# Pairing of the key, value and receptance projection matmuls on the tensor engine, with a new region order and matching semaphore counts

A Trainium2 kernel in raw Bass, reviewed for correctness before it was run.

## The reference

~~~python
import numpy as np
import jax
import jax.numpy as jnp
def _softmax(x, axis=-1):
    return jax.nn.softmax(x, axis=axis)
def _gelu(x):
    return jax.nn.gelu(x, approximate=True)
def _silu(x):
    return jax.nn.silu(x)
def _sigmoid(x):
    return jax.nn.sigmoid(x)
def _layernorm(x, axis=-1, eps=1e-05):
    m = jnp.mean(x, axis=axis, keepdims=True)
    v = jnp.var(x, axis=axis, keepdims=True)
    return (x - m) / jnp.sqrt(v + eps)
def _scatter_add(tgt, idx, src, axis=0):
    return tgt.at[idx].add(src)
def _segment_sum(src, seg, n):
    return jax.ops.segment_sum(src, seg, n)
kernel_name = 'mk_vit_tower_d1_tok_img768_r4_ff21cc'
def setup_inputs(seed: int=0):
    np.random.seed(seed)
    _w = jnp.asarray
    def _rec_inputs():
        import jax
        import jax.numpy as jnp
        _rk = jax.random.key(seed)
        x = 7.57192e-06 + 1.00007 * jax.random.normal(jax.random.fold_in(_rk, 1), (32, 3, 96, 96), jnp.float32)
        return x
    x = _rec_inputs()
    def _L0_tok_setup():
        import jax, jax.numpy as jnp
        import numpy as np
        PATCH = 16
        def _shift2d(x, shift):
            l, r, t, b = shift
            H, W = (x.shape[2], x.shape[3])
            xp = jnp.pad(x, ((0, 0), (0, 0), (max(t, 0), max(b, 0)), (max(l, 0), max(r, 0))))
            h0 = max(-t, 0)
            w0 = max(-l, 0)
            return xp[:, :, h0:h0 + H, w0:w0 + W]
        key = jax.random.key(seed)
        k1, k2 = jax.random.split(key)
        B, C, H, W = (64, 3, 224, 224)
        dim = 192
        patch_dim = PATCH * PATCH * 5 * C
        x = jax.random.normal(k1, (B, C, H, W), dtype=jnp.float32)
        ln_weight = jnp.ones((patch_dim,), dtype=jnp.float32)
        ln_bias = jnp.zeros((patch_dim,), dtype=jnp.float32)
        proj_weight = jax.random.normal(k2, (dim, patch_dim), dtype=jnp.float32) * patch_dim ** (-0.5)
        proj_bias = jnp.zeros((dim,), dtype=jnp.float32)
        return {'x': x, 'ln_weight': ln_weight, 'ln_bias': ln_bias, 'proj_weight': proj_weight, 'proj_bias': proj_bias}
    _L0_tok_all = _L0_tok_setup()
    _L0_tok_in = {k: v for k, v in _L0_tok_all.items() if k in ('ln_weight', 'ln_bias', 'proj_weight', 'proj_bias')}
    del _L0_tok_all
    def _L0_attn_setup():
        import jax, jax.numpy as jnp
        import numpy as np
        B, T, C = (16, 512, 192)
        def _wkv(k, v, w, u):
            Bb, Tt, Cc = k.shape
            def step(carry, kv):
                num, den, mx = carry
                kt, vt = kv
                m_out = jnp.maximum(mx, kt + u)
                e1 = jnp.exp(mx - m_out)
                e2 = jnp.exp(kt + u - m_out)
                out = (e1 * num + e2 * vt) / (e1 * den + e2)
                m_new = jnp.maximum(mx + w, kt)
                e1s = jnp.exp(mx + w - m_new)
                e2s = jnp.exp(kt - m_new)
                return ((e1s * num + e2s * vt, e1s * den + e2s, m_new), out)
            init = (jnp.zeros((Bb, Cc), k.dtype), jnp.zeros((Bb, Cc), k.dtype), jnp.full((Bb, Cc), -1e+38, k.dtype))
            _, outs = jax.lax.scan(step, init, (jnp.swapaxes(k, 0, 1), jnp.swapaxes(v, 0, 1)))
            return jnp.swapaxes(outs, 0, 1)
        key = jax.random.key(seed)
        ks = jax.random.split(key, 10)
        s = 0.02
        return {'x': jax.random.normal(ks[0], (B, T, C), dtype=jnp.float32), 'time_decay': jax.random.normal(ks[1], (C,), dtype=jnp.float32) * 0.5, 'time_first': jax.random.normal(ks[2], (C,), dtype=jnp.float32) * 0.5, 'mix_k': jax.random.uniform(ks[3], (C,), dtype=jnp.float32), 'mix_v': jax.random.uniform(ks[4], (C,), dtype=jnp.float32), 'mix_r': jax.random.uniform(ks[5], (C,), dtype=jnp.float32), 'Wk': jax.random.normal(ks[6], (C, C), dtype=jnp.float32) * s, 'Wv': jax.random.normal(ks[7], (C, C), dtype=jnp.float32) * s, 'Wr': jax.random.normal(ks[8], (C, C), dtype=jnp.float32) * s, 'Wo': jax.random.normal(ks[9], (C, C), dtype=jnp.float32) * s}
    _L0_attn_all = _L0_attn_setup()
    _L0_attn_in = {k: v for k, v in _L0_attn_all.items() if k in ('time_decay', 'time_first', 'mix_k', 'mix_v', 'mix_r', 'Wk', 'Wv', 'Wr', 'Wo')}
    del _L0_attn_all
    def _L0_ffn_setup():
        import math
        import jax, jax.numpy as jnp
        import numpy as np
        B, L, D = (8, 1024, 192)
        E = 16
        TOP_K = 2
        F_EXP = 4 * D
        F_SH = F_EXP * 2 // 4
        key = jax.random.key(seed)
        ks = jax.random.split(key, 8)
        s = lambda fan_in: 1.0 / math.sqrt(fan_in)
        return {'hidden_states': jax.random.normal(ks[0], (B, L, D), jnp.float32), 'gate_weight': jax.random.uniform(ks[1], (E, D), jnp.float32, -s(D), s(D)), 'Wg': jax.random.uniform(ks[2], (E, F_EXP, D), jnp.float32, -s(D), s(D)), 'Wu': jax.random.uniform(ks[3], (E, F_EXP, D), jnp.float32, -s(D), s(D)), 'Wd': jax.random.uniform(ks[4], (E, D, F_EXP), jnp.float32, -s(F_EXP), s(F_EXP)), 'Ws_g': jax.random.uniform(ks[5], (F_SH, D), jnp.float32, -s(D), s(D)), 'Ws_u': jax.random.uniform(ks[6], (F_SH, D), jnp.float32, -s(D), s(D)), 'Ws_d': jax.random.uniform(ks[7], (D, F_SH), jnp.float32, -s(F_SH), s(F_SH))}
    _L0_ffn_all = _L0_ffn_setup()
    _L0_ffn_in = {k: v for k, v in _L0_ffn_all.items() if k in ('gate_weight', 'Wg', 'Wu', 'Wd', 'Ws_g', 'Ws_u', 'Ws_d')}
    del _L0_ffn_all
    return {'x': x, 'L0_tok_ln_weight': _L0_tok_in['ln_weight'], 'L0_tok_ln_bias': _L0_tok_in['ln_bias'], 'L0_tok_proj_weight': _L0_tok_in['proj_weight'], 'L0_tok_proj_bias': _L0_tok_in['proj_bias'], 'L0_attn_time_decay': _L0_attn_in['time_decay'], 'L0_attn_time_first': _L0_attn_in['time_first'], 'L0_attn_mix_k': _L0_attn_in['mix_k'], 'L0_attn_mix_v': _L0_attn_in['mix_v'], 'L0_attn_mix_r': _L0_attn_in['mix_r'], 'L0_attn_Wk': _L0_attn_in['Wk'], 'L0_attn_Wv': _L0_attn_in['Wv'], 'L0_attn_Wr': _L0_attn_in['Wr'], 'L0_attn_Wo': _L0_attn_in['Wo'], 'L0_ffn_gate_weight': _L0_ffn_in['gate_weight'], 'L0_ffn_Wg': _L0_ffn_in['Wg'], 'L0_ffn_Wu': _L0_ffn_in['Wu'], 'L0_ffn_Wd': _L0_ffn_in['Wd'], 'L0_ffn_Ws_g': _L0_ffn_in['Ws_g'], 'L0_ffn_Ws_u': _L0_ffn_in['Ws_u'], 'L0_ffn_Ws_d': _L0_ffn_in['Ws_d']}
def reference(x, L0_tok_ln_weight, L0_tok_ln_bias, L0_tok_proj_weight, L0_tok_proj_bias, L0_attn_time_decay, L0_attn_time_first, L0_attn_mix_k, L0_attn_mix_v, L0_attn_mix_r, L0_attn_Wk, L0_attn_Wv, L0_attn_Wr, L0_attn_Wo, L0_ffn_gate_weight, L0_ffn_Wg, L0_ffn_Wu, L0_ffn_Wd, L0_ffn_Ws_g, L0_ffn_Ws_u, L0_ffn_Ws_d):
    import jax
    import jax.numpy as jnp
    def _L0_tok_ref(x, ln_weight, ln_bias, proj_weight, proj_bias):
        import jax, jax.numpy as jnp
        import numpy as np
        PATCH = 16
        def _shift2d(x, shift):
            l, r, t, b = shift
            H, W = (x.shape[2], x.shape[3])
            xp = jnp.pad(x, ((0, 0), (0, 0), (max(t, 0), max(b, 0)), (max(l, 0), max(r, 0))))
            h0 = max(-t, 0)
            w0 = max(-l, 0)
            return xp[:, :, h0:h0 + H, w0:w0 + W]
        shifts = ((1, -1, 0, 0), (-1, 1, 0, 0), (0, 0, 1, -1), (0, 0, -1, 1))
        xc = jnp.concatenate([x] + [_shift2d(x, s) for s in shifts], axis=1)
        B, C5, H, W = xc.shape
        p = PATCH
        h, w = (H // p, W // p)
        t = xc.reshape(B, C5, h, p, w, p)
        t = t.transpose(0, 2, 4, 3, 5, 1).reshape(B, h * w, p * p * C5)
        mu = jnp.mean(t, axis=-1, keepdims=True)
        var = jnp.mean(jnp.square(t - mu), axis=-1, keepdims=True)
        tn = (t - mu) * jax.lax.rsqrt(var + 1e-05) * ln_weight + ln_bias
        return jnp.einsum('bnk,dk->bnd', tn, proj_weight) + proj_bias
    def _L0_attn_ref(x, time_decay, time_first, mix_k, mix_v, mix_r, Wk, Wv, Wr, Wo):
        import jax, jax.numpy as jnp
        import numpy as np
        B, T, C = (16, 512, 192)
        def _wkv(k, v, w, u):
            Bb, Tt, Cc = k.shape
            def step(carry, kv):
                num, den, mx = carry
                kt, vt = kv
                m_out = jnp.maximum(mx, kt + u)
                e1 = jnp.exp(mx - m_out)
                e2 = jnp.exp(kt + u - m_out)
                out = (e1 * num + e2 * vt) / (e1 * den + e2)
                m_new = jnp.maximum(mx + w, kt)
                e1s = jnp.exp(mx + w - m_new)
                e2s = jnp.exp(kt - m_new)
                return ((e1s * num + e2s * vt, e1s * den + e2s, m_new), out)
            init = (jnp.zeros((Bb, Cc), k.dtype), jnp.zeros((Bb, Cc), k.dtype), jnp.full((Bb, Cc), -1e+38, k.dtype))
            _, outs = jax.lax.scan(step, init, (jnp.swapaxes(k, 0, 1), jnp.swapaxes(v, 0, 1)))
            return jnp.swapaxes(outs, 0, 1)
        x_prev = jnp.pad(x, ((0, 0), (1, 0), (0, 0)))[:, :-1]
        k = jnp.einsum('btc,dc->btd', x * mix_k + x_prev * (1.0 - mix_k), Wk)
        v = jnp.einsum('btc,dc->btd', x * mix_v + x_prev * (1.0 - mix_v), Wv)
        r = jax.nn.sigmoid(jnp.einsum('btc,dc->btd', x * mix_r + x_prev * (1.0 - mix_r), Wr))
        w = -jnp.exp(time_decay)
        wkv = _wkv(k, v, w, time_first)
        return jnp.einsum('btc,dc->btd', r * wkv, Wo)
    def _L0_ffn_ref(hidden_states, gate_weight, Wg, Wu, Wd, Ws_g, Ws_u, Ws_d):
        import math
        import jax, jax.numpy as jnp
        import numpy as np
        B, L, D = (8, 1024, 192)
        E = 16
        TOP_K = 2
        F_EXP = 4 * D
        F_SH = F_EXP * 2 // 4
        b, l, d = hidden_states.shape
        n = b * l
        x = hidden_states.reshape(n, d)
        scores = jax.nn.sigmoid(x @ gate_weight.T)
        capacity = math.ceil(n / E * TOP_K)
        topk_score, topk_ids = jax.lax.top_k(scores.T, capacity)
        xg = x[topk_ids]
        gate = jax.nn.silu(jnp.einsum('ecd,efd->ecf', xg, Wg))
        up = jnp.einsum('ecd,efd->ecf', xg, Wu)
        out = jnp.einsum('ecf,edf->ecd', gate * up, Wd)
        out = out * topk_score[..., None]
        y = jnp.zeros((n, d), x.dtype).at[topk_ids.reshape(-1)].add(out.reshape(-1, d))
        y = y.reshape(b, l, d)
        shared = jax.nn.silu(hidden_states @ Ws_g.T) * (hidden_states @ Ws_u.T) @ Ws_d.T
        return y + shared
    h = _L0_tok_ref(x, L0_tok_ln_weight, L0_tok_ln_bias, L0_tok_proj_weight, L0_tok_proj_bias)
    h = h + _L0_attn_ref(_layernorm(h, axis=-1), L0_attn_time_decay, L0_attn_time_first, L0_attn_mix_k, L0_attn_mix_v, L0_attn_mix_r, L0_attn_Wk, L0_attn_Wv, L0_attn_Wr, L0_attn_Wo)
    h = h + _L0_ffn_ref(_layernorm(h, axis=-1), L0_ffn_gate_weight, L0_ffn_Wg, L0_ffn_Wu, L0_ffn_Wd, L0_ffn_Ws_g, L0_ffn_Ws_u, L0_ffn_Ws_d)
    return h
_drawn_inputs = setup_inputs
def setup_inputs(seed=0):
    import zlib
    import numpy as np
    out = dict(_drawn_inputs(seed))
    spreads = {'L0_tok_ln_weight': (1.0, 0.2),
     'L0_tok_ln_bias': (0.0, 0.1),
     'L0_tok_proj_bias': (0.0, 0.1)}
    factors = {'L0_attn_time_decay': 7.82,
     'L0_attn_time_first': 7.973,
     'L0_attn_mix_k': 8.0,
     'L0_attn_mix_v': 6.263,
     'L0_attn_mix_r': 8.0,
     'L0_attn_Wk': 8.0,
     'L0_attn_Wr': 8.0}
    for name, (base, spread) in spreads.items():
        noise = np.random.default_rng([zlib.crc32(name.encode()), seed]).standard_normal(out[name].shape)
        drawn = base * np.exp(spread * noise) if base else spread * noise
        out[name] = jnp.asarray(drawn.astype(out[name].dtype))
    for name, factor in factors.items():
        out[name] = (out[name] * factor).astype(out[name].dtype)
    return out
~~~

## The kernel before

This version passed the check below.

Parts that the change does not touch are left out, as marked.

~~~python
import concourse.bass as bass
from concourse import mybir
from contextlib import ExitStack
B, CH, HW, PATCH = 32, 3, 96, 16
SEG = (HW // PATCH) ** 2
T = B * SEG
C = 192
CB = C - 128
PD = PATCH * PATCH * 5 * CH
WIN = CH * ((PATCH + 2) ** 2 - 4)
KC = 120
NJ = WIN // KC
NT = T // 128
NS = T // SEG + T // SEG // 2
SA = B
HT = T // 2
E, TOPK = 16, 2
CAP = -(-T // E * TOPK)
HC = CAP // 2
F = 4 * C
FM = F // 128
FS = F * 2 // 4
FSM = FS // 128
XSC = 256.0
WSC = 2048.0
XH = 4 * 128 + 2 * E
FD = FM * C
WE = 2 * F + F + FD
WX = 2 * (2 * F + FD) + 2 * F
RING = 4
ROUNDS = 15
LN_EPS = 1e-5
NEG = -1e38
def vit_tower_kernel(nc, xwin, wshift, kconst, proj_b, chan, wattn, gate_t, wshared, wexp_gu, wexp_d, wexp_last, out):
# ... lines 35 to 39 left out
    ALU = mybir.AluOpType
    ACT = mybir.ActivationFunctionType
    AX = mybir.AxisListType
    ds = bass.ds
    ctx = ExitStack()
    with ctx:
        def sb(name, shape, dt=fp32):
            return ctx.enter_context(nc.sbuf_tensor(name, shape, dt))
        def sem(name):
            return ctx.enter_context(nc.semaphore(name))
        xrows = nc.dram_tensor("xrows", (T, XH // 2), i32).ap()
        SL = NS * (SEG + 1)
# ... lines 52 to 60 left out
        KCN = sb("KCN", [KC, NJ, 11])
# ... lines 62 to 70 left out
        XW = sb("XW", [128, NT * XH // 2], i32)
# ... lines 72 to 79 left out
        WA = sb("WA", [128, 8, C])
        WG = sb("WG", [128, 2, E])
        GZ = sb("GZ", [128, 3, 8, 128], f16)
        WGs = sb("WGs", [128, 2, E])
        WGh = sb("WGh", [128, 3, E], f16)
        WS = sb("WS", [128, 2 * (2 * FS + FSM * C) + 2 * FS], f16)
# ... lines 86 to 90 left out
        xt, dx = flat(R2, 0), flat(R2, 1)
        xm = [flat(R2, 2 + m) for m in range(3)]
        kp, mm, cc, aa, bb, vv, bv, er = (slot(R1, k) for k in range(8))
        rf = ring[:].rearrange("p r w -> p (r w)").bitcast(fp32)
        num, den, e1, e2, nn, wp = (slot(rf, k) for k in range(6))
        tt = cc
        yy = flat(R1, 0)
        yA, yB = yy[:, 0:T], yy[:, T:T + HT]
        yv = yy.rearrange("p (s t) -> p s t", s=NS)
        xt2 = R2[:, 0:2 * T].bitcast(f16).rearrange("p (k t) -> p k t", k=4)
# ... lines 101 to 142 left out
        sg = R2[:, o_hot:o_hot + FM * CAP].rearrange("p (m t) -> p m t", m=FM)
        hf = R2[:, o_hot + FM * CAP:o_hot + 2 * FM * CAP].rearrange("p (m t) -> p m t", m=FM)
        hT = R2[:, 0:2 * FM * CAP].bitcast(f16).rearrange("p (b x m t) -> p b x m t", b=2, x=2, m=FM)
        assert o_hot + 2 * FM * CAP <= 5 * SL
# ... lines 147 to 159 left out
        ps = ctx.enter_context(nc.psum_tensor("ps", [128, 8, 512], fp32))
# ... lines 161 to 214 left out
        s_pad = sem("s_pad")
        s_proj = sem("s_proj")
        s_ev = sem("s_ev")
        s_v = sem("s_v")
        s_arg = sem("s_arg")
# ... lines 220 to 247 left out
        s_ed = sem("s_ed")
        s_yo = sem("s_yo")
        s_add = [sem(f"s_add{k}") for k in range(2)]
        block = ctx.enter_context(nc.Block())
        scores = xr[:, :, 512:XH].bitcast(fp32)
        def split_hi(a, w, to, f, d, c0=0, c1=None):
            c1 = 2 * f + d if c1 is None else c1
            return a.activation(to[:, c0:c1], w[:, c0:c1], ACT.Copy, scale=WSC)
        def split_hi_last(a, w, to, f, d, u):
            n, p = 2 * f + d, 64 * u
            return a.activation(to[p:p + 64, 2 * n + f * u:2 * n + f * u + f], w[p:p + 64, n:n + f], ACT.Copy, scale=WSC)
        def split_lo(v, w, to, f, d, c0=0, c1=None):
            n = 2 * f + d
            c1 = n if c1 is None else c1
            return v.scalar_tensor_tensor(to[:, n + c0:n + c1], w[:, c0:c1], WSC, to[:, c0:c1], ALU.mult, ALU.subtract)
        def split_lo_last(v, w, to, f, d, u):
            n, p, q = 2 * f + d, 64 * u, 64 - 64 * u
            c = 2 * n + f * u
            return v.scalar_tensor_tensor(to[q:q + 64, c:c + f], w[p:p + 64, n:n + f], WSC, to[p:p + 64, c:c + f],
                                          ALU.mult, ALU.subtract)
        shared_work = [("hidden", c) for c in range(3)]
        for n in range(1, 4):
            shared_work += [("hidden", 3 * n)] * (n < 3) + [("out", 3 * n - 3 + k) for k in range(3)]
            shared_work += [("hidden", 3 * n + k) for k in (1, 2)] * (n < 3)
        parts = {"R": (2 * F + FD, WE), "G": (0, 2 * F), "D": (2 * F, 2 * F + FD)}
        def tokcol(i):
            return i // 2, 256 * (i % 2)
        wexp = {"G": wexp_gu, "D": wexp_d, "R": wexp_last}
        ln_parts = ((0, 4), (4, NT))
        groups = ((0, 0, SA // 2), (0, SA // 2, SA), (1, SA, NS))
        second = (0, 2, 1)
        def transposed_out(copy, j):
            return copy(xt2[:, 2 * (j % 2):2 * (j % 2) + 2, 512 * (j // 2):512 * (j // 2) + 512],
                        ps[:, j, :].bitcast(f16).rearrange("p (k t) -> p k t", k=2))
        def views(s0, s1):
            return (lambda x: x[:, s0:s1, :].rearrange("p s t -> p (s t)"), lambda x: x[:, s0:s1, 1:],
                    lambda x: x[:, s0:s1, 0:SEG])
        def times_ids(eng, k):
            g4 = slice(4 * k, 4 * k + 4)
            eng.tensor_tensor(A1[:, g4, :], A0[:, g4, :], ids[:, g4].unsqueeze(2).to_broadcast([HC, 4, 128]),
                              ALU.mult).then_inc(s_a1[k], 1)
        @block.sync
        def _(sp):
            sp.dma_start(KCN[:], kconst).then_inc(s_kc, 16)
            sp.dma_start(chn[:], chan).then_inc(s_ch, 16)
            for j in range(NJ):
                sp.dma_start(Ws[:, j], wshift[:, j]).then_inc(s_ws[j], 16)
                sp.dma_start(Xs[:, j], xwin[:, j]).then_inc(s_xw[j], 16)
            sp.dma_start(pbr[:], proj_b).then_inc(s_pb, 16)
            sp.dma_start(WA[:], wattn).then_inc(s_wa, 16)
            sp.dma_start(WG[:], gate_t).then_inc(s_wg, 16)
            sp.wait_ge(s_y, 3)
            sp.dma_start(raw[:, 1, 0:3 * FS + FSM * C], wshared).then_inc(s_rawS, 16)
            for b in range(2):
                if b:
                    sp.wait_ge(s_slo, 1)
                for x, (c0, c1) in parts.items():
                    sp.dma_start(raw[:, b, c0:c1], wexp[x][b]).then_inc(s_raw[x][b], 16)
            sp.wait_ge(s_row, 1)
            sp.dma_start(xrows.rearrange("(i p) c -> p i c", p=128), XW[:].rearrange("p (i c) -> p i c", i=NT)).then_inc(s_rowd, 16)
            for n in range(3):
                sp.wait_ge(s_ysh, 3 * (n + 1))
                sp.dma_start(out[384 * n:384 * (n + 1), :].rearrange("(i p) c -> p i c", p=128),
                             h[:, 3 * n:3 * n + 3]).then_inc(s_yd, 16)
            wpair = {x: w.rearrange("(g b) p w -> g b p w", b=2) for x, w in wexp.items()}
            with sp.Fori(1, E // 2) as pair:
                for b in range(2):
                    for x, (c0, c1) in parts.items():
                        sp.wait_ge(s_lo[x], pair * 2 + (b - 1))
                        sp.dma_start(raw[:, b, c0:c1], wpair[x][ds(pair, 1), b].rearrange("a p w -> p (a w)")).then_inc(s_raw[x][b], 16)
        @block.gpsimd
        def _(pool):
# ... lines 320 to 338 left out
            g.tensor_copy(same[:], samef[:, 0, :])
            pool.wait_ge(s_const, 1)
            g.tensor_copy(ident16[:], ident[:])
            g.tensor_copy(before[:], samef[:, 1, :]).then_inc(s_const, 1)
            g.iota(ids[:].rearrange("p (h s) -> p h s", h=2), pattern=[[HC, 2], [CAP, 8]], base=0,
                   channel_multiplier=1, allow_small_or_imprecise_dtypes=True).then_inc(s_const, 1)
            g.memset(trial[:], 0).then_inc(s_const, 1)
            pool.wait_ge(s_const, 4)
            for b in range(ROUNDS):
                for c in range(1, 4):
                    last = g.memset(trial[:, b, c:c + 1], c << (2 * (ROUNDS - 1 - b)))
            last.then_inc(s_const, 1)
            for j in range(NJ):
                pool.wait_ge(s_lbp, j + 1)
                if j == 0:
                    g.tensor_copy(lbs, lbp[:, 0]).then_inc(s_lb, 1)
                else:
                    pool.wait_ge(s_lb, j)
                    g.tensor_tensor(lbs, lbs, lbp[:, j % 2], ALU.add).then_inc(s_lb, 1)
            g.memset(wp[:, :, 1:], 0.0)
            g.memset(wp[:, :, 0], NEG).then_inc(s_pad, 1)
            for k, (v, r) in enumerate(((ex2, rstd0), (bag[:, :, 1], rstd1), (bag[:, :, 1], rstd2))):
                if k == 2:
                    pool.wait_ge(s_gwh, 2)
                    for w in range(3):
                        for s in range(8):
                            last = g.tensor_copy(GZ[:, w, s, :].rearrange("p (e q) -> p e q", e=E)[:, :, s], WGh[:, w, :])
                    last.then_inc(s_gz, 1)
                    for n, k_ in enumerate(second):
                        q, s0, s1 = groups[k_]
                        fl, cur, prev = views(s0, s1)
                        pool.wait_ge(s_ev, 8 + 2 * k_)
                        pool.wait_ge(s_exp, 4 * n + 4)
                        g.tensor_tensor(cur(tt), cur(e2), cur(vv), ALU.mult).then_inc(s_tt, 1)
                        pool.wait_ge(s_num, n + 1)
                        g.tensor_tensor(cur(nn), cur(e1), prev(num), ALU.mult).then_inc(s_nn, 1)
                        pool.wait_ge(s_nn, 3 * n + 1)
                        pool.wait_ge(s_tt, n + 1)
                        g.tensor_tensor(cur(nn), cur(nn), cur(tt), ALU.add).then_inc(s_nn, 1)
                        pool.wait_ge(s_nn, 3 * n + 2)
                        pool.wait_ge(s_ev, 14 + 2 * k_)
                        g.tensor_tensor(cur(nn), cur(nn), cur(er), ALU.mult).then_inc(s_nn, 1)
                for j, (i0, i1) in enumerate(ln_parts):
                    pool.wait_ge(s_var[k], j + 1 if k else 1)
                    g.tensor_scalar(r[:, i0:i1], v[:, i0:i1], LN_EPS, 1.0 if k < 2 else XSC ** -2, ALU.add,
                                    ALU.mult).then_inc(s_pl, 1)
                    pool.wait_ge(s_pl, 7 + 2 * k + j)
                    g.tensor_tensor(r[:, i0:i1], r[:, i0:i1], half[:, i0:i1], ALU.pow).then_inc(s_rs[k], 1)
                if k == 0:
                    g.memset(kp[:, :, 0], NEG)
                    g.memset(mm[:, :, 0], NEG)
                    for x in (vv, aa, bv, bb):
                        last = g.memset(x[:, :, 0], 0.0)
                    last.then_inc(s_pad, 1)
                    pool.wait_ge(s_pad, 1)
                    pool.wait_ge(s_w, 1)
                    for q, (s0, s1) in enumerate(((0, SA), (SA, NS))):
                        g.tensor_scalar(wp[:, s0:s1, 1:], wp[:, s0:s1, 1:], wdec[:, q:q + 1], None,
                                        ALU.subtract).then_inc(s_pad, 1)
                if k == 1:
                    for q, (c0, c1) in enumerate(((0, T), (T, T + HT))):
                        pool.wait_ge(s_mixp, q + 1)
                        g.tensor_tensor(xm[2][:, c0:c1], xm[2][:, c0:c1], xt[:, c0:c1], ALU.add).then_inc(s_mixr, 1)
            for i in range(NT):
                pool.wait_ge(s_xhi, i + 1)
                pool.wait_ge(s_xn[1], i + 1)
                g.tensor_tensor(xr[:, i, 256 + C:512], xn[:, i, 128:C], xr[:, i, C:256], ALU.subtract).then_inc(s_xlo2, 1)
            def first_lo(x):
                pool.wait_ge(s_hi[x], 1)
                w, to, n = raw[:, 0, :], ring[:, 0, :], 2 * F + FD
                if x == "R":
                    for u in range(2):
# ... lines 411 to 453 left out
            for e in range(E):
                for q in range(2):
                    pool.wait_ge(s_hhi, 2 * e + q + 1)
                    g.tensor_tensor(hT[:, e % 2, 1, 3 * q:3 * q + 3, :], hf[:, 3 * q:3 * q + 3, :],
                                    hT[:, e % 2, 0, 3 * q:3 * q + 3, :], ALU.subtract).then_inc(s_h, 1)
                if e:
# ... lines 460 to 466 left out
        def _(act):
# ... lines 468 to 470 left out
                if j >= 2:
                    act.wait_ge(s_sq, j - 1)
                a.activation(Xq[:, j % 2, :], Xs[:, j, :], ACT.Square).then_inc(s_xq, 1)
                if j == 0:
                    act.wait_ge(s_kc, 16)
                act.wait_ge(s_ws[j], 16)
                if j >= 2:
                    act.wait_ge(s_lb, j - 1)
                for s in range(5):
                    last = a.activation(lbp[:, j % 2, s, :], Ws[:, j, s, :], ACT.Copy, scale=KCN[:, j, 5 + s:6 + s])
                last.then_inc(s_lbp, 1)
            act.wait_ge(s_ch, 16)
            a.activation(wdec[:], chn[:, :, 3], ACT.Exp).then_inc(s_w, 1)
            act.wait_ge(s_tp[0], 4)
            a.copy(xt[:, 0:512], ps[:, 0, :])
            a.copy(xt[0:64, T:T + 512], ps[0:64, 3, :])
            act.wait_ge(s_tp[0], 8)
            a.copy(xt[:, 512:1024], ps[:, 1, :])
            a.copy(xt[0:64, T + 512:T + HT], ps[0:64, 4, 0:64])
            a.copy(xt[64:128, T:T + 448], ps[0:64, 4, 64:512])
            act.wait_ge(s_tp[0], 9)
            a.copy(xt[:, 1024:T], ps[:, 2, 0:128]).then_inc(s_xt[0], 1)
            a.copy(xt[64:128, T + 448:T + HT], ps[0:64, 5, 0:128]).then_inc(s_xt[0], 1)
            act.wait_ge(s_mix, 5)
            for q, (c0, c1) in enumerate(((0, T), (T, T + HT))):
                a.activation(xm[2][:, c0:c1], dx[:, c0:c1], ACT.Copy, scale=mix1[:, q, 2:3]).then_inc(s_mixp, 1)
            act.wait_ge(s_pad, 4)
            def region(n):
                return ps[:, n % 8, 0:288].rearrange("p (s t) -> p s t", t=SEG)
            def keys_or_values(x, n0):
                for n in range(n0, n0 + 6):
                    q = n % 6
                    act.wait_ge(s_proj, n + 1)
                    a.copy(x[:, 8 * q:8 * q + 8, 1:SEG + 1], region(n)).then_inc(s_ev, 1)
            def exponentials(k_):
                q, s0, s1 = groups[k_]
                for k, x in enumerate((aa, bb, e1, e2)):
                    act.wait_ge(s_arg, 4 * k_ + k + 1)
                    a.activation(x[:, s0:s1, 1:], x[:, s0:s1, 1:], ACT.Exp).then_inc(s_exp, 1)
            keys_or_values(kp, 0)
            exponentials(second[0])
            keys_or_values(vv, 6)
            exponentials(second[1])
            exponentials(second[2])
            for n in range(12, 18):
                q = n % 6
                act.wait_ge(s_proj, n + 1)
                a.activation(er[:, 8 * q:8 * q + 8, 1:SEG + 1], region(n), ACT.Sigmoid).then_inc(s_ev, 1)
            a.activation(early[:], chn[:, 0, 3:4], ACT.Exp)
            for i in range(NT):
                act.wait_ge(s_xn[1], i + 1)
                a.copy(xr[:, i, 0:C], xn[:, i, :])
                a.copy(xr[:, i, C:256], xn[:, i, 128:C]).then_inc(s_xhi, 1)
            for j in (0, 2):
                act.wait_ge(s_tp[1], 4 * (j // 2 + 1))
                transposed_out(a.copy, j)
            act.wait_ge(s_tp[1], NT)
            a.copy(xt2[:, :, 1024:T], ps[:, 4, 0:256].bitcast(f16).rearrange("p (k t) -> p k t", k=4)).then_inc(s_xt[1], 1)
            act.wait_ge(s_rawS, 16)
            split_hi(a, raw[:, 1, :], WS, FS, FSM * C)
            for u in range(2):
                last = split_hi_last(a, raw[:, 1, :], WS, FS, FSM * C, u)
            last.then_inc(s_shi, 1)
            def first_hi(x):
                c0, c1 = parts[x]
                act.wait_ge(s_raw[x][0], 16)
                a.activation(raw[:, 0, c0:c1], raw[:, 0, c0:c1], ACT.Copy, scale=WSC).then_inc(s_scl, 1)
                act.wait_ge(s_scl, 1 + "RGD".index(x))
                if x == "R":
                    for u in range(2):
                        p, n = 64 * u, 2 * F + FD
                        last = a.copy(ring[p:p + 64, 0, 2 * n + F * u:2 * n + F * u + F], raw[p:p + 64, 0, n:n + F])
                else:
                    last = a.copy(ring[:, 0, c0:c1], raw[:, 0, c0:c1])
                last.then_inc(s_hi[x], 1)
            act.wait_ge(s_sl, 1)
            a.activation(sc, ps[:, 6, 0:CAP], ACT.Exp, scale=-1.0 / (XSC * WSC)).then_inc(s_es, 1)
# ... lines 548 to 572 left out
            def gates(g4, k):
# ... lines 574 to 579 left out
                for q in range(2):
# ... lines 581 to 589 left out
                    act.wait_ge(s_hf, 2 * e + q + 1)
                    a.copy(hT[:, b, 0, 3 * q:3 * q + 3, :], hf[:, 3 * q:3 * q + 3, :]).then_inc(s_hhi, 1)
                    if q == 0 and ahead:
                        split_hi_last(a, raw[:, b, :], to, F, FD, 1).then_inc(s_hi["R"], 1)
# ... lines 594 to 608 left out
        def _(dve):
# ... lines 610 to 656 left out
            def normalise(k, r, j):
                dve.wait_ge(s_rs[k], j + 1)
                dve.wait_ge(s_var[k], j + 1)
                for i in range(*ln_parts[j]):
                    v.tensor_scalar(xn[:, i, 0:C], h[:, i, :], bag[:, i, 0:1], r[:, i:i + 1],
                                    ALU.subtract, ALU.mult).then_inc(s_xn[k - 1], 1)
            for j, (i0, i1) in enumerate(ln_parts):
                dve.wait_ge(s_rs[0], j + 1)
                for i in range(i0, i1):
# ... lines 666 to 671 left out
            dve.wait_ge(s_wg, 16)
            v.tensor_scalar(WGs[:], WG[:], WSC, None, ALU.mult).then_inc(s_gwh, 1)
            dve.wait_ge(s_gwh, 1)
            v.tensor_copy(WGh[:, 0, :], WGs[:, 0, :])
            v.tensor_copy(WGh[0:64, 2, :], WGs[0:64, 1, :]).then_inc(s_mix, 1)
            dve.wait_ge(s_mix, 1)
            v.tensor_tensor(WGh[:, 1, :], WGs[:, 0, :], WGh[:, 0, :], ALU.subtract)
            v.tensor_tensor(WGh[64:128, 2, :], WGs[0:64, 1, :], WGh[0:64, 2, :], ALU.subtract).then_inc(s_gwh, 1)
            v.tensor_scalar(mix1[:], chn[:, :, 0:3], -1.0, None, ALU.add).then_inc(s_mix, 1)
            for j in range(2):
                normalise(1, rstd1, j)
            dve.wait_ge(s_xt[0], 1)
            v.tensor_tensor(dx[:, 1:T], xt[:, 1:T], xt[:, 0:T - 1], ALU.subtract).then_inc(s_mix, 1)
            dve.wait_ge(s_xt[0], 2)
            v.tensor_tensor(dx[:, T + 1:], xt[:, T + 1:], xt[:, T:NS * SEG - 1], ALU.subtract).then_inc(s_mix, 1)
            dve.wait_ge(s_mix, 4)
            v.tensor_copy(dx.rearrange("p (s t) -> p s t", t=SEG)[:, :, 0],
                          xt.rearrange("p (s t) -> p s t", t=SEG)[:, :, 0]).then_inc(s_mix, 1)
            dve.wait_ge(s_mix, 5)
            for m in range(2):
                for q, (c0, c1) in enumerate(((0, T), (T, T + HT))):
                    v.scalar_tensor_tensor(xm[m][:, c0:c1], dx[:, c0:c1], mix1[:, q, m:m + 1], xt[:, c0:c1],
                                           ALU.mult, ALU.add).then_inc(s_mix, 1)
            u = [0]
            def step(ins):
                u[0] += 1
                ins.then_inc(s_v, 1)
                dve.wait_ge(s_v, u[0])
            dve.wait_ge(s_pad, 4)
            for n, (q, s0, s1) in enumerate(groups):
                fl, cur, prev = views(s0, s1)
                dve.wait_ge(s_ev, 2 * n + 2)
                step(v.tensor_tensor_scan(fl(mm), fl(wp), fl(kp), NEG, ALU.add, ALU.max))
                v.scalar_tensor_tensor(cur(cc), prev(mm), wp[:, s0, 1:2], cur(kp), ALU.add, ALU.subtract)
                step(v.scalar_tensor_tensor(cur(nn), cur(kp), chn[:, q, 4:5], prev(mm), ALU.add, ALU.subtract))
                v.tensor_scalar(cur(aa), cur(cc), 0.0, None, ALU.min).then_inc(s_arg, 1)
                v.tensor_scalar(cur(bb), cur(cc), -1.0, 0.0, ALU.mult, ALU.min).then_inc(s_arg, 1)
                v.tensor_scalar(cur(e1), cur(nn), -1.0, 0.0, ALU.mult, ALU.min).then_inc(s_arg, 1)
                v.tensor_scalar(cur(e2), cur(nn), 0.0, None, ALU.min).then_inc(s_arg, 1)
            for n, k_ in enumerate(second):
                q, s0, s1 = groups[k_]
                fl, cur, prev = views(s0, s1)
                dve.wait_ge(s_ev, 8 + 2 * k_)
                dve.wait_ge(s_exp, 4 * n + 2)
                v.tensor_tensor(cur(bv), cur(bb), cur(vv), ALU.mult).then_inc(s_v, 1)
                step(v.tensor_tensor_scan(fl(den), fl(aa), fl(bb), 0.0, ALU.mult, ALU.add))
                u[0] += 1
                dve.wait_ge(s_v, u[0])
                v.tensor_tensor_scan(fl(num), fl(aa), fl(bv), 0.0, ALU.mult, ALU.add).then_inc(s_num, 1)
                dve.wait_ge(s_exp, 4 * n + 4)
                step(v.tensor_tensor(cur(bb), cur(e1), prev(den), ALU.mult))
                step(v.tensor_tensor(cur(bb), cur(bb), cur(e2), ALU.add))
                sm = (s0 + s1) // 2
                x, y, xy = bb[:, s0:sm, 1:], bb[:, sm:s1, 1:], mm[:, s0:sm, 1:]
                step(v.tensor_tensor(xy, x, y, ALU.mult))
                step(v.reciprocal(xy, xy))
                v.tensor_tensor(aa[:, s0:sm, 1:], xy, y, ALU.mult)
                step(v.tensor_tensor(aa[:, sm:s1, 1:], xy, x, ALU.mult))
                dve.wait_ge(s_nn, 3 * n + 3)
                v.tensor_tensor(yv[:, s0:s1, :], cur(nn), cur(aa), ALU.mult).then_inc(s_y, 1)
            for i0, i1 in ln_parts:
                for i in range(i0, i1):
                    dve.wait_ge(s_at, min(NT, i // 2 * 2 + 2))
                    v.tensor_tensor(h[:, i, :], h[:, i, :], ps[:, i // 2, 256 * (i % 2):256 * (i % 2) + C],
                                    ALU.add).then_inc(s_res, 1)
                    if i > i0:
                        dve.wait_ge(s_res, i)
                        tile_stats(2, i - 1)
                dve.wait_ge(s_res, i1)
                tile_stats(2, i1 - 1)
                aggregate(2, i0, i1)
            for j, (i0, i1) in enumerate(ln_parts):
                normalise(2, rstd2, j)
                for i in range(i0, i1):
# ... lines 746 to 776 left out
            def count(b):
                for c, to in enumerate((scr, gt, eq)):
                    last = v.tensor_scalar(to, sc, cands[:, b % 2, c + 1:c + 2].bitcast(fp32), None, ALU.is_ge, ALU.add,
                                           accum_out=cnt[:, c:c + 1])
# ... lines 781 to 821 left out
            count(0)
            for b, (kind, i) in enumerate(shared_work):
                if b < ROUNDS:
                    decide(b)
# ... lines 826 to 875 left out
            def hidden(g4, k):
# ... lines 877 to 881 left out
                for q in range(2):
                    dve.wait_ge(s_sg, 2 * e + q + 1)
                    dve.wait_ge(s_eu, 2 * e + q + 1)
                    if not (isinstance(g4, int) and e == 0):
                        dve.wait_ge(s_h, 2 * e + q - 1)
                    v.scalar_tensor_tensor(hf[:, 3 * q:3 * q + 3, :], ps[:, 2 + q, 0:3 * CAP].rearrange("p (m t) -> p m t", m=3),
                                           1.0 / WSC, sg[:, 3 * q:3 * q + 3, :], ALU.mult, ALU.mult).then_inc(s_hf, 1)
                    if ahead:
# ... lines 890 to 901 left out
        def _(pe):
            t = nc.tensor
            pe.wait_ge(s_kc, 16)
            pe.wait_ge(s_ones, 1)
            for j in range(NJ):
                pe.wait_ge(s_ws[j], 16)
                pe.wait_ge(s_xw[j], 16)
                pe.wait_ge(s_wc, j + 1)
                t.matmul(ps[:, 5, 0:C], ones[0:KC, :], Wc[:, j, 0:C], start=(j == 0), stop=(j == NJ - 1),
                         skip_group_check=True)
                for i in range(NT):
                    b, c = tokcol(i)
                    last = t.matmul(ps[:, b, c:c + C + 1], Xs[:, j, 128 * i:128 * i + 128], Wc[:, j, :],
                                    start=(j == 0 and c == 0), stop=(j == NJ - 1), skip_group_check=True)
            last.then_inc(s_tok, 1)
            pe.wait_ge(s_sq, NJ)
            for i in range(NT):
                last = t.matmul(ps[:, 6, i:i + 1], sqs[:, 128 * i:128 * i + 128], ones[0:KC, 0:1],
                                start=(i == 0), stop=(i == NT - 1), skip_group_check=True)
            last.then_inc(s_tok, 1)
            pe.wait_ge(s_lb, NJ)
            for s in range(5):
                t.matmul(ps[:, 7, 0:C], ones[0:KC, :], lbs[:, s, :], start=(s == 0), stop=False)
            pe.wait_ge(s_pb, 16)
            t.matmul(ps[:, 7, 0:C], ones[0:1, :], pbr[0:1, :], start=False, stop=True).then_inc(s_tok, 1)
            for i in range(NT):
                if i == 0:
                    pe.wait_ge(s_const, 1)
                pe.wait_ge(s_xn[0], i + 1)
                t.transpose(ps[:, i // 4, 128 * (i % 4):128 * (i % 4) + 128], xn[:, i, 0:128], ident[:])
                last = t.transpose(ps[0:64, 3 + i // 4, 128 * (i % 4):128 * (i % 4) + 128], xn[:, i, 128:C], ident[:])
                last.then_inc(s_tp[0], 1)
            pe.wait_ge(s_wa, 16)
            pe.wait_ge(s_xt[0], 2)
            for n in range(18):
                m, q = n // 6, n % 6
                if n >= 8:
                    pe.wait_ge(s_ev, n - 7)
                if m < 2:
                    pe.wait_ge(s_mix, 5 + 2 * (m + 1))
                else:
                    pe.wait_ge(s_mixr, 2)
                if q < 4:
                    hf = q // 2
                    o_ = ps[:, n % 8, 0:288]
                    t.matmul(o_, WA[:, m, 0:128], xm[m][:, 288 * q:288 * q + 288], start=True, stop=False)
                    t.matmul(o_, WA[64 * hf:64 * hf + 64, 4 + m, 0:128],
                             xm[m][64 * hf:64 * hf + 64, T + 288 * (q % 2):T + 288 * (q % 2) + 288],
                             start=False, stop=True).then_inc(s_proj, 1)
                else:
                    for hf in range(2):
                        o_ = ps[64 * hf:64 * hf + 64, n % 8, 0:288]
                        c = HT * hf + 288 * (q - 4)
                        t.matmul(o_, WA[:, m, 128:C], xm[m][:, c:c + 288], start=True, stop=False)
                        last = t.matmul(o_, WA[64 * hf:64 * hf + 64, 4 + m, 128:C],
                                        xm[m][64 * hf:64 * hf + 64, T + 288 * (q - 4):T + 288 * (q - 4) + 288],
                                        start=False, stop=True)
                    last.then_inc(s_proj, 1)
            pe.wait_ge(s_ev, 18)
            def main_channels(i, first):
                b, c = tokcol(i)
                return t.matmul(ps[:, b, c:c + C], yA[:, 128 * i:128 * i + 128], WA[:, 3, :],
                                start=(first and c == 0), stop=not first, skip_group_check=True)
            whole = HT // 128
            pe.wait_ge(s_y, 1)
            for i in range(whole):
                main_channels(i, True)
            pe.wait_ge(s_y, 2)
            for i in range(NT):
                b, c = tokcol(i)
                pieces = ([(0, 128, 0, 128 * i)] if i < 4 else [(0, 64, 0, 512), (64, 128, 64, 0)] if i == 4
                          else [(0, 128, 64, 128 * i - HT)])
                for p0, p1, k0, c0 in pieces:
                    last = t.matmul(ps[p0:p1, b, c:c + C], yB[k0:k0 + 64, c0:c0 + p1 - p0], WA[k0:k0 + 64, 7, :],
                                    start=(i >= whole and c == 0), stop=(i < whole), skip_group_check=True)
                if i < whole:
                    last.then_inc(s_at, 1)
            pe.wait_ge(s_y, 3)
            for i in range(whole, NT):
                main_channels(i, False).then_inc(s_at, 1)
            pe.wait_ge(s_const, 2)
            for i in range(NT):
                pe.wait_ge(s_xhi, i + 1)
                pe.wait_ge(s_xlo, i + 1)
                pe.wait_ge(s_xlo2, i + 1)
                for k in range(4):
                    c = 256 * (k % 2) + 64 * (i % 4)
                    to = ps[:, 2 * (i // 4) + k // 2, c:c + 64] if i < 8 else ps[:, 4, 64 * k:64 * k + 64]
                    last = t.transpose(to.bitcast(f16), xr[:, i, 128 * k:128 * k + 128], ident16[:])
# ... lines 991 to 995 left out
            for s in range(8):
                for x, (w, k) in enumerate(terms):
                    last = t.matmul(ps[:, 6, 0:CAP], GZ[:, w, s, :], xt2[:, k, CAP * s:CAP * s + CAP],
                                    start=(s == 0 and x == 0), stop=(s == 7 and x == 4))
            last.then_inc(s_sl, 1)
            for i in range(NT):
                for x, (w, k) in enumerate(terms):
                    last = t.matmul(ps[:, 7, E * i:E * i + E], xt2[:, k, 128 * i:128 * i + 128], WGh[:, w, :],
                                    start=(x == 0), stop=(x == 4))
            last.then_inc(s_st, 1)
            pe.wait_ge(s_est, 1)
            pe.wait_ge(s_slo, 1)
            def split_product(o_, W, f, d, w, m, x):
                n = 2 * f + d
                hi = f * w + 128 * m
                last_ch = 2 * n + f * w + 128 * m
                for y, (c, k) in enumerate(((hi, 0), (n + hi, 0), (hi, 2), (last_ch, 1), (last_ch, 3))):
                    last = t.matmul(o_, W[:, c:c + 128], x[k], start=(y == 0), stop=(y == 4))
                return last
            def total(b):
                pe.wait_ge(s_cnt, b + 1)
                t.matmul(ps[:, 7, 256:259], same[:], cnt[:, 0:3], start=True, stop=True).then_inc(s_tot, 1)
            def above():
                pe.wait_ge(s_cnt, ROUNDS + 1)
                t.matmul(ps[:, 7, 260:261], same[:], cnt[:, 0:1], start=True, stop=True)
                t.matmul(ps[:, 7, 261:262], before[:], cnt[:, 1:2], start=True, stop=True).then_inc(s_rp, 1)
            for b, (kind, i) in enumerate(shared_work):
                if b == ROUNDS:
                    above()
# ... lines 1025 to 1032 left out
                else:
# ... lines 1034 to 1037 left out
                    for m in range(FSM):
                        for y, (x, w) in enumerate(((0, 0), (0, 1), (1, 0))):
                            c = (2 * FS + FSM * C) * w + 2 * FS + C * m
                            last = t.matmul(ps[:, 4 + i % 2, 0:C], hsT[:, x, m, 128 * k:128 * k + 128], WS[:, c:c + C],
# ... lines 1042 to 1045 left out
                if b == ROUNDS:
                    pe.wait_ge(s_cnt, ROUNDS + 2)
                    t.matmul(ps[:, 7, 262:263], before[:], cnt[:, 0:1], start=True, stop=True).then_inc(s_rp, 1)
            pe.wait_ge(s_cnt, ROUNDS + 3)
            for d, x in enumerate((af, bf)):
                for hh in range(2):
                    last = t.transpose(ps[0:HC, 6, 256 * d + 128 * hh:256 * d + 128 * hh + 128],
# ... lines 1053 to 1061 left out
            pe.wait_ge(s_mask, 1)
            t.matmul(ps[0:HC, 7, 320:320 + 2 * E], Lr, rmask[:].rearrange("p e h -> p (e h)"), start=True,
                     stop=True).then_inc(s_rp, 1)
            def xg_in(k):
                for hh in range(2):
                    for x in range(4):
                        o_ = ps[:, 4, HC * x + HC // 2 * hh:HC * x + HC // 2 * hh + HC // 2]
                        last = t.transpose(o_.bitcast(f16), xg[:, k, hh, 128 * x:128 * x + 128], ident16[0:HC, 0:HC])
                last.then_inc(s_xgt, 1)
            def up(g4, k):
# ... lines 1072 to 1076 left out
                for q in range(2):
                    if not (isinstance(g4, int) and e == 0):
                        pe.wait_ge(s_hf, 2 * e + q - 1)
                    for w in range(2):
                        for m in range(3 * q, 3 * q + 3):
                            o_ = ps[:, 2 * w + q, CAP * (m - 3 * q):CAP * (m - 3 * q) + CAP]
                            last = split_product(o_, ring[:, k, :], F, FD, w, m, [xgT[:, b, x, :] for x in range(4)])
                        last.then_inc(s_eg if w == 0 else s_eu, 1)
                if not (isinstance(g4, int) and e == E - 1):
                    pe.wait_ge(s_xg[(k + 1) % 4], g4 * 32 + 32 * ((k + 1) // 4 + 1))
                    xg_in((k + 1) % 4)
            def down(g4, k):
# ... lines 1089 to 1093 left out
                for hh in range(2):
                    for m in range(FM):
                        for y, (x, w) in enumerate(((0, 0), (0, 1), (1, 0))):
                            c = (2 * F + FD) * w + 2 * F + C * m
                            last = t.matmul(ps[0:HC, 5 + k % 2, 256 * hh:256 * hh + C],
# ... lines 1099 to 1113 left out
def kernel(**inputs):
# ... lines 1115 to 1130 left out
    def in_window(a):
        w = a.reshape(PATCH, PATCH, 5, CH, -1)
        full = _np.zeros((5, CH, W2, W2, w.shape[-1]), a.dtype)
        for s, (r, c) in enumerate(places):
            full[s, :, r:r + PATCH, c:c + PATCH] = w[:, :, s].transpose(2, 0, 1, 3)
        return full[:, pc, pr, pw].reshape(5, NJ, KC, -1).transpose(2, 1, 0, 3)
# ... lines 1137 to 1150 left out
    def ffn(g, u, d):
        g, u, d = (_np.swapaxes(x, -1, -2) for x in (g, u, d))
        d = d.reshape(d.shape[:-2] + (-1, 128, C))
        d = _np.swapaxes(d, -3, -2).reshape(d.shape[:-3] + (128, -1))
        low = _np.concatenate([g[..., 128:, :], u[..., 128:, :]], axis=-2)
        return _np.concatenate([g[..., :128, :], u[..., :128, :], d, low], axis=-1)
    wshared = ffn(*(src["L0_ffn_Ws_" + k] for k in "gud"))
    wexp = ffn(*(src["L0_ffn_W" + k] for k in "gud"))
    given = {"xwin": xwin, "wshift": wshift, "kconst": kconst, "proj_b": src["L0_tok_proj_bias"][None, :],
             "chan": chan, "wattn": wattn, "gate_t": gate_t, "wshared": wshared,
             "wexp_gu": wexp[..., :2 * F], "wexp_d": wexp[..., 2 * F:-F], "wexp_last": wexp[..., -F:]}
    nc = _bacc.Bacc("TRN2", target_bir_lowering=False, num_devices=1)
    arrays, args = {}, []
    for name, a in given.items():
        a = _np.ascontiguousarray(a)
        arrays[f"in_{name}"] = a
        args.append(nc.dram_tensor(f"in_{name}", a.shape, _mybir.dt.from_np(a.dtype), kind="ExternalInput").ap())
    args.append(nc.dram_tensor("out_h", (T, C), _mybir.dt.float32, kind="ExternalOutput").ap())
# ... lines 1169 to 1172 left out
~~~

## The change

The change issues the 18 projection regions in pairs, so that the two 64-row matmuls that finish a pair sit next to each other and use different halves of the array's rows. Regions 0 and 2, then 1 and 3, then 4 and 5 share a step, and each member of a pair has its own PSUM bank. The scalar engine evacuates in the same order through the table `regions`. The vector and GpSimd engines take their wait counts from `needs`, which says how many evacuations a group has to see.

~~~diff
--- before.py
+++ after.py
@@ -275,8 +275,10 @@
         wexp = {"G": wexp_gu, "D": wexp_d, "R": wexp_last}
         ln_parts = ((0, 4), (4, NT))
         groups = ((0, 0, SA // 2), (0, SA // 2, SA), (1, SA, NS))
         second = (0, 2, 1)
+        regions = (0, 2, 1, 3, 4, 5)
+        needs = (4, 4, 6)
         def transposed_out(copy, j):
             return copy(xt2[:, 2 * (j % 2):2 * (j % 2) + 2, 512 * (j // 2):512 * (j // 2) + 512],
                         ps[:, j, :].bitcast(f16).rearrange("p (k t) -> p k t", k=2))
         def views(s0, s1):
@@ -366,18 +368,18 @@
                     last.then_inc(s_gz, 1)
                     for n, k_ in enumerate(second):
                         q, s0, s1 = groups[k_]
                         fl, cur, prev = views(s0, s1)
-                        pool.wait_ge(s_ev, 8 + 2 * k_)
+                        pool.wait_ge(s_ev, 6 + needs[k_])
                         pool.wait_ge(s_exp, 4 * n + 4)
                         g.tensor_tensor(cur(tt), cur(e2), cur(vv), ALU.mult).then_inc(s_tt, 1)
                         pool.wait_ge(s_num, n + 1)
                         g.tensor_tensor(cur(nn), cur(e1), prev(num), ALU.mult).then_inc(s_nn, 1)
                         pool.wait_ge(s_nn, 3 * n + 1)
                         pool.wait_ge(s_tt, n + 1)
                         g.tensor_tensor(cur(nn), cur(nn), cur(tt), ALU.add).then_inc(s_nn, 1)
                         pool.wait_ge(s_nn, 3 * n + 2)
-                        pool.wait_ge(s_ev, 14 + 2 * k_)
+                        pool.wait_ge(s_ev, 12 + needs[k_])
                         g.tensor_tensor(cur(nn), cur(nn), cur(er), ALU.mult).then_inc(s_nn, 1)
                 for j, (i0, i1) in enumerate(ln_parts):
                     pool.wait_ge(s_var[k], j + 1 if k else 1)
                     g.tensor_scalar(r[:, i0:i1], v[:, i0:i1], LN_EPS, 1.0 if k < 2 else XSC ** -2, ALU.add,
@@ -498,9 +500,9 @@
             def region(n):
                 return ps[:, n % 8, 0:288].rearrange("p (s t) -> p s t", t=SEG)
             def keys_or_values(x, n0):
                 for n in range(n0, n0 + 6):
-                    q = n % 6
+                    q = regions[n % 6]
                     act.wait_ge(s_proj, n + 1)
                     a.copy(x[:, 8 * q:8 * q + 8, 1:SEG + 1], region(n)).then_inc(s_ev, 1)
             def exponentials(k_):
                 q, s0, s1 = groups[k_]
@@ -512,9 +514,9 @@
             keys_or_values(vv, 6)
             exponentials(second[1])
             exponentials(second[2])
             for n in range(12, 18):
-                q = n % 6
+                q = regions[n % 6]
                 act.wait_ge(s_proj, n + 1)
                 a.activation(er[:, 8 * q:8 * q + 8, 1:SEG + 1], region(n), ACT.Sigmoid).then_inc(s_ev, 1)
             a.activation(early[:], chn[:, 0, 3:4], ACT.Exp)
             for i in range(NT):
@@ -699,9 +701,9 @@
                 dve.wait_ge(s_v, u[0])
             dve.wait_ge(s_pad, 4)
             for n, (q, s0, s1) in enumerate(groups):
                 fl, cur, prev = views(s0, s1)
-                dve.wait_ge(s_ev, 2 * n + 2)
+                dve.wait_ge(s_ev, needs[n])
                 step(v.tensor_tensor_scan(fl(mm), fl(wp), fl(kp), NEG, ALU.add, ALU.max))
                 v.scalar_tensor_tensor(cur(cc), prev(mm), wp[:, s0, 1:2], cur(kp), ALU.add, ALU.subtract)
                 step(v.scalar_tensor_tensor(cur(nn), cur(kp), chn[:, q, 4:5], prev(mm), ALU.add, ALU.subtract))
                 v.tensor_scalar(cur(aa), cur(cc), 0.0, None, ALU.min).then_inc(s_arg, 1)
@@ -710,9 +712,9 @@
                 v.tensor_scalar(cur(e2), cur(nn), 0.0, None, ALU.min).then_inc(s_arg, 1)
             for n, k_ in enumerate(second):
                 q, s0, s1 = groups[k_]
                 fl, cur, prev = views(s0, s1)
-                dve.wait_ge(s_ev, 8 + 2 * k_)
+                dve.wait_ge(s_ev, 6 + needs[k_])
                 dve.wait_ge(s_exp, 4 * n + 2)
                 v.tensor_tensor(cur(bv), cur(bb), cur(vv), ALU.mult).then_inc(s_v, 1)
                 step(v.tensor_tensor_scan(fl(den), fl(aa), fl(bb), 0.0, ALU.mult, ALU.add))
                 u[0] += 1
@@ -932,32 +934,35 @@
                 last = t.transpose(ps[0:64, 3 + i // 4, 128 * (i % 4):128 * (i % 4) + 128], xn[:, i, 128:C], ident[:])
                 last.then_inc(s_tp[0], 1)
             pe.wait_ge(s_wa, 16)
             pe.wait_ge(s_xt[0], 2)
-            for n in range(18):
-                m, q = n // 6, n % 6
+            for n in range(0, 18, 2):
+                m, q = n // 6, regions[n % 6]
                 if n >= 8:
-                    pe.wait_ge(s_ev, n - 7)
+                    pe.wait_ge(s_ev, n - 6)
                 if m < 2:
                     pe.wait_ge(s_mix, 5 + 2 * (m + 1))
                 else:
                     pe.wait_ge(s_mixr, 2)
+                low, high = ps[:, n % 8, 0:288], ps[:, n % 8 + 1, 0:288]
                 if q < 4:
-                    hf = q // 2
-                    o_ = ps[:, n % 8, 0:288]
-                    t.matmul(o_, WA[:, m, 0:128], xm[m][:, 288 * q:288 * q + 288], start=True, stop=False)
-                    t.matmul(o_, WA[64 * hf:64 * hf + 64, 4 + m, 0:128],
-                             xm[m][64 * hf:64 * hf + 64, T + 288 * (q % 2):T + 288 * (q % 2) + 288],
-                             start=False, stop=True).then_inc(s_proj, 1)
+                    pair = [(low, q, 0), (high, q + 2, 1)]
+                    for o_, r_, hf in pair:
+                        t.matmul(o_, WA[:, m, 0:128], xm[m][:, 288 * r_:288 * r_ + 288], start=True, stop=False)
+                    for o_, r_, hf in pair:
+                        t.matmul(o_, WA[64 * hf:64 * hf + 64, 4 + m, 0:128],
+                                 xm[m][64 * hf:64 * hf + 64, T + 288 * q:T + 288 * q + 288],
+                                 start=False, stop=True).then_inc(s_proj, 1)
                 else:
-                    for hf in range(2):
-                        o_ = ps[64 * hf:64 * hf + 64, n % 8, 0:288]
-                        c = HT * hf + 288 * (q - 4)
-                        t.matmul(o_, WA[:, m, 128:C], xm[m][:, c:c + 288], start=True, stop=False)
-                        last = t.matmul(o_, WA[64 * hf:64 * hf + 64, 4 + m, 128:C],
-                                        xm[m][64 * hf:64 * hf + 64, T + 288 * (q - 4):T + 288 * (q - 4) + 288],
-                                        start=False, stop=True)
-                    last.then_inc(s_proj, 1)
+                    for k, o_ in enumerate((low, high)):
+                        for hf in range(2):
+                            c = HT * hf + 288 * k
+                            t.matmul(o_[64 * hf:64 * hf + 64], WA[:, m, 128:C], xm[m][:, c:c + 288], start=True, stop=False)
+                        for hf in range(2):
+                            last = t.matmul(o_[64 * hf:64 * hf + 64], WA[64 * hf:64 * hf + 64, 4 + m, 128:C],
+                                            xm[m][64 * hf:64 * hf + 64, T + 288 * k:T + 288 * k + 288],
+                                            start=False, stop=True)
+                        last.then_inc(s_proj, 1)
             pe.wait_ge(s_ev, 18)
             def main_channels(i, first):
                 b, c = tokcol(i)
                 return t.matmul(ps[:, b, c:c + C], yA[:, 128 * i:128 * i + 128], WA[:, 3, :],
~~~

## The check

The check is the build for the chip, then a run in the instruction-level simulator with its race detector on. The run must end, and the outputs must be finite and agree with the reference within bounds. The ways it can end:

A. it passes
B. a data race: two accesses to the same memory (SBUF, PSUM or DRAM) that nothing orders, a PSUM bank conflict among them
C. a semaphore race: a wait that different increments can meet, or an increment or clear that is not ordered with a wait and can change what the wait sees
D. deadlock or hang: instructions wait on each other for ever, whether the build finds the cycle, the simulator stops, or the run times out
E. NaN or inf turns up in an output or on the way
F. wrong values: finite, but they differ from the reference by more than the check allows
G. a read of memory that was never written or still holds another tile's data, or an access out of bounds
H. the build refuses the kernel: no space, an operand or instruction that the hardware rules do not allow, or a check of the builder such as low-precision accumulation
I. the chip stops the program with an error

## The review, before the run

**Region mapping.** `regions = (0, 2, 1, 3, 4, 5)` gives PE q = 0, 1, 4 at n % 6 = 0, 2, 4.
- For q < 4, `low` is region q and `high` is region q + 2, so n = 0..3 produce regions 0, 2, 1, 3. ACT reads with `q = regions[n % 6]`, the same sequence.
- The old low-channel offset was `T + 288 * (q % 2)` with `hf = q // 2`. The new one is `T + 288 * q` with q in {0, 1} and hf 0 or 1 from `pair`, which is equal for all four regions.
- For regions 4 and 5, `c = HT * hf + 288 * k` equals the old `288 * (q - 4)` form.

**Banks and s_ev on PE.** n is even, so `n % 8 + 1` is at most 7.
- Region n + 1 reuses the bank of n - 7, which is free at s_ev ≥ n - 6. That is the new wait, and it also covers region n.
- The values are 2, 4, 6, 8, 10 for n = 8..16.
- Banks 0 to 5 are first reused after `pe.wait_ge(s_xt[0], 2)`. Banks 6 and 7 are first reused at n = 6, behind s_mix ≥ 9, as before.

**s_proj.** There are still 18 increments. In the main pairs, low's closing matmul gives n + 1 and high's gives n + 2. In the last pair each `last.then_inc(s_proj, 1)` follows all four matmuls of its bank. PE completes matmuls in order, so ACT's wait for n + 1 implies a finished bank n. While ACT reads low, PE writes high, a different bank.

**needs = (4, 4, 6).**
- Group 0 (regions 0, 1) is complete after three evacuations, group 1 (regions 2, 3) after four, group 2 after six.
- Values therefore need 9, 10, 12 and the waits are 10, 10, 12.
- Receptance needs 15, 16, 18 and the waits are 16, 16, 18.
- Every wait is sufficient, and ACT is the only producer of `s_ev` in the code shown.
- ACT's writes to other regions during a DVE scan touch disjoint segment ranges.
- `yv` overlays `kp`, but DVE has waited for s_ev ≥ 6 and finished its `kp` reads before it writes `yv`.

**Deadlock.**
- ACT evacuates six keys before `exponentials(0)`, and DVE's three argument passes need only s_ev 4, 4, 6. They do not need the values.
- Pool's s_ev ≥ 16 needs ACT past both later exponentials, whose `s_arg` DVE produces before its second loop.
- PE needs only s_ev ≥ 10 for its last pair, and ACT reaches 10 from s_proj ≤ 10.
- `s_mixr` comes from Pool's k == 1 pass, before the k == 2 loop that waits on `s_ev`. No cycle is left.

**Open accumulation groups (least trust).** Two groups are now open at once without `skip_group_check`.
- In the main pairs they lie in different banks.
- In the last pair they share a bank but take partitions 0–63 and 64–127. The Trainium skill's page "PSUM — Partial Sum Buffer" makes the cleared region bank × written quadrants and says groups in different quadrants of one bank are independent.
- The unchanged i == 4 `pieces` already issue two starts on those partition halves of one bank, and `main_channels(4, False)` accumulates on both. A start that cleared all partitions would have spoiled that sum in the passing version.
- That code skips the group check, so a check coarser than the quadrant could still refuse the new order. This is the remaining doubt.

**Row-tile concurrency.** The closing matmuls of a main pair use different row halves and different banks. In the last pair they use different row halves and different quadrants of one bank. The i == 4 pieces already run back to back in that shape.

**Names and shapes.** `hf`, `k` and `pair` are local to the PE function. `o_[64 * hf:64 * hf + 64]` slices partitions of a [128, 288] view. `regions` and `needs` are defined in the enclosing scope.

**Numerics.** Each output still sums its full-height matmul and then its 64-row matmul, in the same order and dtype. No element is left unwritten: all six regions of each of the three projections are covered.

Chances: A 88%, B 2%, C 1%, D 1%, E 0.5%, F 2%, G 0.5%, H 4.5%, I 0.5%.

Forecast: A

## The result

The version passed the check.

## Which parts matter

Each of these was run through the same check:

- the change without its part at lines 370 to 379 (from `pool.wait_ge(s_ev, 8 + 2 * k_)`) of the kernel before: failed with a data race ("RaceCondition: Single-core race (core 0) / READ(R1) without proper synchronization with prior op WRITE(R1) which is Activation instruction #71, but this READ is only synchronized with Activation instructions through #70. / Prior Instruction I-823 : ACT TensorCopy wait:S[s_proj]>=9 out=[dt.float32@R1_set+9177:[[16896, 128], [37, 8], [1, 36]]] in=[dt.float32@ps_set:[[4096, 128], [1, 288]]]  update:S[s_ev]++1")
- the change without its part at lines 516 to 703 (from `q = n % 6`) of the kernel before: read memory that it had not written, or went out of bounds ("RuntimeError: Attempt to read data for sbuf tensor R1 (id: 6) accessed memory that's partially uninitialized")
- the change without its part at lines 936 to 959 (from `for n in range(18):`) of the kernel before: gave wrong values ("output 0 (32, 36, 192): relative error 1.719e-01 (under 2e-2 is asked for); farthest at (17, 17, 131): -2.046806812286377 for -0.7040179967880249")

## Why

**Region order.** The tensor engine now produces each projection in the order 0, 2, 1, 3, 4, 5. The scalar engine evacuates it with `q = regions[n % 6]`. `s_proj` only counts, so it cannot tell which region is in a bank; the two orders must agree by construction. The run without the tensor-engine part shows what happens when they do not. Its producer order is 0, 1, 2, 3, the evacuation still follows `regions`, and segments 8–15 and 16–23 of each projection change places. That run ended with wrong values, relative error 1.719e-01. The farthest element lies in image 17, which is inside region 2.

**Prefix counts, values.** Group 0 holds segments 0–15, that is regions 0 and 1, and region 1 is now the third evacuation. `needs = (4, 4, 6)` gives value waits of 10, 10 and 12, against real needs of 9, 10 and 12. The old `8 + 2 * k_` differs only for group 0, where it gives 8.

The run without GpSimd's new waits failed on exactly that. The prior write waits for `S[s_proj]>=9`, so it is n = 8, the third value region. Its offset is 9177 = 5 * 1776 + 8 * 37 + 1, which is `vv` from segment 8, or region 1. The read was ordered only one scalar-engine instruction earlier. The message does not name the reader. By the code it is GpSimd's `g.tensor_tensor(cur(tt), cur(e2), cur(vv), ALU.mult)` for group 0. Its other wait, `s_exp` ≥ 4, is met before any value is evacuated.

**Prefix counts, keys.** The first scan reads `fl(kp)` over segments 0–15. With the old `2 * n + 2` it would start at `s_ev` = 2, when only regions 0 and 2 are in place. The run without the part at 516 to 703 read unwritten memory in R1, where `kp` lies. That part also holds the sigmoid's `q`, so the run does not separate the two lines. A wrong sigmoid order would misplace regions rather than leave one empty, so the scan's wait fits the message better.

**Bank reuse.** A trip now writes banks n % 8 and n % 8 + 1. Region n + 1 takes the bank of region n − 7, which is evacuated at `s_ev` = n − 6. That is the line `pe.wait_ge(s_ev, n - 6)`. With the old n − 7, the second bank of the pair could be overwritten before its evacuation (not run).

**Two open accumulation groups.** In the main pairs the groups lie in banks n % 8 and n % 8 + 1. In the last pair they share a bank but write partitions 0–63 and 64–127. The builder and the simulator accepted this without `skip_group_check`, and the values agreed with the reference.

**Operands.** For q in {0, 1}, `T + 288 * q` with `hf` from `pair` equals the old `T + 288 * (q % 2)` with `hf = q // 2`. Regions 4 and 5 keep their columns, with k in place of q − 4. Each output still takes its full-height matmul first and its 64-row matmul second.

**Not settled.** No run leaves out only the key and value evacuation order or only the vector engine's value wait. By the code, the latter would again read region 1 of `vv` behind a wait of 8 (not run). No timing is shown.

## On a chip

The trn2 skill page "PSUM — Partial Sum Buffer" measures different quadrants of one bank as independent accumulation groups. It also quotes a vendor rule that different row tiles must not access one bank at the same time. In the last pair, the two closing matmuls use different row halves and different quadrants of one bank, now back to back, and nothing shown runs that on a chip. Whether the pairs overlap and save time is equally open.

## The review in hindsight

The forecast was right. The deciding step was: "Group 0 (regions 0, 1) is complete after three evacuations, group 1 (regions 2, 3) after four, group 2 after six." From it the review derived value needs of 9, 10, 12 and checked them against waits of 10, 10, 12. The run without GpSimd's new waits fails at just that ninth evacuation.

It also checked that the producer's order and the evacuation's order are the same sequence. The run without the tensor-engine part shows that this agreement carries the values.

Its least trusted place was the group check on two groups open in one bank. It could not close that from the code, because the older `pieces` matmuls skip the check, and it said so. The passing run closed it. For row halves sharing a bank it leaned on those same `pieces`, which supports the simulator result but not a chip run.

## What to carry to other kernels

When the order in which pieces are produced changes, recompute for every consumer the position of its last needed piece, on each engine separately. A wait that was exact for the old order can fall one short, as the wait of 8 did here against a need of 9. A counting semaphore says how many pieces are done, not which ones, so a permutation must be the same at the producer and at the copy-out. A mismatch there gave finite wrong values and no race report.
